# A change to a kernel

A Trainium2 kernel in raw Bass. Each change is traced through the code before it is run; then its result is given, and at the end why.

## The inputs

From the reference program:

~~~python
kernel_name = 'mk_recurrent_d1_jaxref_r2_96d178'
~~~

The reference program's inputs, by name, type and shape:

~~~text
L0_attn_x: float32 [8, 1024, 512]
L0_attn_local_qkv_w: float32 [512, 384]
L0_attn_sparse_qkv_w: float32 [512, 384]
L0_attn_memory_bank: float32 [64, 128]
L0_attn_memory_proj_w: float32 [512, 128]
L0_attn_mem_out_w: float32 [256, 128]
L0_attn_mem_out_b: float32 [128]
L0_attn_pred_in_w: float32 [512, 128]
L0_attn_pred_in_b: float32 [128]
L0_attn_pred1_w: float32 [128, 256]
L0_attn_pred1_b: float32 [256]
L0_attn_pred2_w: float32 [256, 128]
L0_attn_pred2_b: float32 [128]
L0_attn_warboss_w: float32 [512, 512]
L0_attn_warboss_b: float32 [512]
L0_ffn_w1: float32 [512, 2048]
L0_ffn_b1: float32 [2048]
L0_ffn_w2: float32 [2048, 512]
L0_ffn_b2: float32 [512]
~~~

## The kernel

This version passes the check below. Parts that the changes do not touch are left out, as marked.

~~~python
from contextlib import ExitStack
from dataclasses import dataclass
import concourse.bass as bass
from concourse import mybir
F32 = mybir.dt.float32
F32R = mybir.dt.float32r
I32 = mybir.dt.int32
ALU = mybir.AluOpType
ACT = mybir.ActivationFunctionType
AX_X = mybir.AxisListType.X
P = 128
B, S, D = 8, 1024, 512
HD, MEM = 128, 64
WIDTH = 2048
KT = D // P
HALF = 512
TILES = S // P
HTILES = HALF // P
CH = WIDTH // P
TOPK = max(1, int(S * 0.1))
ROUNDS = (TOPK + 7) // 8
ROUNDS_S = (TOPK // 2 + 7) // 8
STEPS = 2 + (2 * ROUNDS - 1) + (2 * ROUNDS_S - 1) + 2
SCALE = HD ** -0.5
EPS = 1e-5
LOWEST, HIGHEST = -3.0e38, 3.0e38
RSQRT_SEED = float(0x5F3759DF)
NEWTON = 3
WARM = 60
MP, PI, QL, QS, KL, KS, VL, VS = range(8)
JOBS = ["mp", "pi", "ql", "ms", "p1a", "p1b", "qs", "kl", "wt", "ks", "p2",
        "tr0", "tr1", "tr2", "tr3", "mo", "v0", "v1", "v2", "v3"]
VALUES = ["v0", "v1", "v2", "v3"]
FIRST_JOBS = ["mp", "pi", "ql", "ms", "p1a", "p1b", "qs", "kl", "ks", "v0", "v1", "wt", "tr0", "p2", "tr1", "mo",
              "tr2", "tr3", "v2", "v3"]
BANKS = 6
BANK_SHIFT = 4
HALVES = 2 * B
LAST = HALVES - 1
U_KS, U_KL, U_VL, U_VS = 0, 2, 4, 6
T_QL, T_QS, T_MEM, T_PRED = range(4)
def jobs(n):
    return FIRST_JOBS if n == 0 else JOBS
ORDER = [(n, name) for n in range(HALVES) for name in jobs(n) if n < LAST or name[:2] != "tr"]
PLACE = {job: KT + i for i, job in enumerate(ORDER)}
OF_PLACE = {p: job for job, p in PLACE.items()}
def product(nc, out, w_hi, w_lo, x_hi, x_lo, first, last):
    nc.tensor.matmul(out, w_hi, x_hi, start=first, stop=False)
    nc.tensor.matmul(out, w_hi, x_lo, start=False, stop=False)
    return nc.tensor.matmul(out, w_lo, x_hi, start=False, stop=last)
def build(nc, x, w, out):
    xnT_d = nc.dram_tensor("xnT_scratch", [2 * B, P, KT, 2, HALF], F32)
    kv_d = nc.dram_tensor("kv_scratch", [B, P, 8, 2, HALF], F32)
    tile_d = nc.dram_tensor("tile_scratch", [B * TILES, P, 2, 4, P], F32)
    ffn_d = nc.dram_tensor("ffn_scratch", [CH, P, 2, 2, D], F32)
    with ExitStack() as outer:
        def sb(name, shape, dt):
            return outer.enter_context(nc.sbuf_tensor(name, shape, dt))
        def sem(name):
            return outer.enter_context(nc.semaphore(name))
        ident = sb("ident", [P, P], F32)
        ww_hi = sb("ww_hi", [P, KT, D], F32R)
        with nc.sbuf_tensor("ww_raw", [P, KT, D], F32) as ww_raw:
# ... lines 64 to 70 left out
        with nc.sbuf_tensor("ffn", [P, 2, 2, D], F32R) as ffn:
            pass
        shared = Shared(
# ... lines 74 to 76 left out
            scores=outer.enter_context(nc.psum_tensor("scores", [P, S], F32)),
# ... lines 78 to 83 left out
        first = stage1(nc, outer, x, w, xnT_d, kv_d, tile_d, ffn_d, shared)
# ... lines 85 to 87 left out
            def _(sp):
                first.sync(sp)
                second.sync(sp)
            @block.gpsimd
            def _(pool):
                first.gpsimd(pool)
                second.gpsimd(pool)
            @block.scalar
            def _(act):
                first.scalar(act)
                second.scalar(act)
            @block.vector
            def _(dve):
                first.vector(dve)
                second.vector(dve)
            @block.tensor
            def _(pe):
                first.tensor(pe)
                second.tensor(pe)
# ... lines 107 to 158 left out
    def sc(self):
        return self.early[:, 0, :]
    def larger(self):
        return self.early[:, 1, 0:S // 2]
    def smaller(self):
        return self.early[:, 1, S // 2:S]
    def prob(self, i):
        return self.early[:, 2 + i, :]
    def top_l(self):
        return self.ranks[:, 0:8 * ROUNDS]
    def top_s(self):
        return self.ranks[:, 104:105 + 8 * ROUNDS_S]
    def ranked(self):
        return self.ranks[:, 168:169 + 8 * ROUNDS_S]
    def scalars(self):
        kth, nms, mxl, nml = (self.ranks[:, 232:233], self.ranks[:, 234:236], self.ranks[:, 236:237],
                              self.ranks[:, 238:239])
        return kth, nms, mxl, nml, self.ranks[:, 240:242], self.ranks[:, 242:244]
HI, LOW = 0, 1
W1, W2 = 0, 1
def stage1(nc, outer, x, w, xnT_d, kv_d, tile_d, ffn_d, shared):
# ... lines 180 to 182 left out
    scores = shared.scores
    kv_st, tiles_st = shared.kv_st, shared.tiles_st
    XP, PIN, WT = range(3)
    LO = ["xp", "pin", "gelu", "wt"]
    LOW_OF = {"mp": "xp", "pi": "pin", "wt": "wt"}
    KV_SLOT = {"ks": 0, "kl": 1}
    SM_LOADS, BIAS_LOADS = 4, 5
    MIXING_AT, MIXING_BEHIND = (2, 3, 4, 5), "v3"
    FFN_AT = {True: "ks", False: "qs"}
    CONSTS = 3
    with ExitStack() as ctx:
        def sb(name, shape, dt):
            return ctx.enter_context(nc.sbuf_tensor(name, shape, dt))
        def sem(name):
            return outer.enter_context(nc.semaphore(name))
        kv_out = sb("kv_out", [P, 4, 2, HALF], F32R)
        tiles_out = sb("tiles_out", [P, HTILES, 2, 4, P], F32R)
        wp_s = sb("wp_s", [P, 2, KT, 8 * P], F32R)
        wp_hi, wp_lo = wp_s[:, HI, :, :], wp_s[:, LOW, :, :]
        sm_hi = sb("sm_hi", [P, 6, P], F32R)
        sm_lo = sb("sm_lo", [P, 6, P], F32R)
# ... lines 204 to 217 left out
        we = sb("we", [P, HTILES, 2, MEM], F32)
        wp = tiles_out[:, :, :, :, :].rearrange("p t i s n -> p t (i s n)").bitcast(F32)
        ffn = shared.ffn
        small = shared.small
# ... lines 222 to 228 left out
        ps = ctx.enter_context(nc.psum_tensor("ps1", [P, BANKS, 512], F32))
        mp_in = sem("mp_in")
        w_in = [sem(f"w_in{k}") for k in range(KT)]
        ww_in = sem("ww_in")
        sm_in = sem("sm_in")
        bias_in = sem("bias_in")
        rows_in = sem("rows_in")
        ffn_in = sem("ffn_in")
        ffn_h = sem("ffn_h")
        ffn_l = sem("ffn_l")
        ffn_st = sem("ffn_st")
        kv_l = sem("kv1_l")
        v_step = sem("v_step")
        tiles_l = sem("tiles_l")
        consts = sem("consts")
        w_h = sem("w_h")
        w_split = sem("w_split")
        sm_split = sem("sm_split")
        bkT_ps = sem("bkT_ps")
        bkT_out = sem("bkT_out")
        bkT_split = sem("bkT_split")
        bm_ps = sem("bm_ps")
        bm_out = sem("bm_out")
        bm_split = sem("bm_split")
        x_in = sem("x_in")
        x0_in = [sem(f"x0_in{t}") for t in range(HTILES)]
# ... lines 255 to 270 left out
        def done(n, name):
            return PLACE[n, name] + 1
        def bank(n, name):
            return (PLACE[n, name] + BANK_SHIFT) % BANKS
        def bank_free(n, name):
            p = PLACE[n, name]
            return p - BANKS + 1 if p >= BANKS else None
        def lo(n, name):
            return n * len(LO) + LO.index(name) + 1
        def first(n):
            return n == 0
        def sync(sp):
# ... lines 283 to 293 left out
            def column(name):
                return w[name].rearrange("(p a) -> p a", a=1)
# ... lines 296 to 308 left out
            sp.dma_start(half_bias[:, :], w["warboss_b"].partition_broadcast(P)).then_inc(rows_in, 16)
            sp.dma_start(shared.ww_raw[:, :, :], w["warboss_w"].rearrange("(k p) n -> p k n", p=P)).then_inc(ww_in, 16)
            def load_ffn(chunk):
                raw = ffn[:, :, LOW, :].bitcast(F32)
                sp.dma_start(raw[:, W1, :].rearrange("p (k n) -> p k n", n=P),
                             w["w1"].rearrange("(k p) n -> p k n", p=P)[:, :, bass.ds(chunk * P, P)])\
                    .then_inc(ffn_in, 16)
                sp.dma_start(raw[:, W2, :], w["w2"].rearrange("(c p) n -> p c n", p=P)
                             [:, bass.ds(chunk, 1), :].rearrange("p c n -> p (c n)")).then_inc(ffn_in, 16)
            load_ffn(0)
            def first_tile():
                sp.wait_ge(kv_st, 32 * (LAST - 2))
                sp.wait_ge(tiles_st, 16 * (LAST - 2))
                sp.dma_start(shared.tl0[:, :, :, :].bitcast(F32).rearrange("p i s n -> p (i s n)"),
                             tile_d[0, :, :, :, :].rearrange("p i s n -> p (i s n)")).then_inc(shared.tl0_first, 16)
                sp.dma_start(shared.ks[:, :, :, :].bitcast(F32).rearrange("p u s n -> p (u s n)"),
                             kv_d[0, :, U_KS:U_KS + 2, :, :].rearrange("p u s n -> p (u s n)"))\
                    .then_inc(shared.ks_first, 16)
            def first_local():
                sp.dma_start(shared.kl[:, :, :, :].bitcast(F32).rearrange("p u s n -> p (u s n)"),
                             kv_d[0, :, U_KL:U_KL + 2, :, :].rearrange("p u s n -> p (u s n)"))\
                    .then_inc(shared.kl_first, 16)
            def first_slot():
                sp.wait_ge(job_done, done(LAST - 1, "v3"))
                sp.wait_ge(xnT_st, 16 * LAST)
                sp.dma_start(xnT[:, 0, :, :, :].bitcast(F32).rearrange("p k s n -> p (k s n)"),
                             xnT_d[0, :, :, :, :].rearrange("p k s n -> p (k s n)")).then_inc(shared.xnT_first, 16)
                sp.dma_start(shared.tl1[:, :, :, :].bitcast(F32).rearrange("p i s n -> p (i s n)"),
                             tile_d[1, :, :, :, :].rearrange("p i s n -> p (i s n)")).then_inc(shared.tl1_first, 16)
                sp.dma_start(shared.w10[:, :, :].bitcast(F32).rearrange("p s n -> p (s n)"),
                             ffn_d[0, :, W1, :, :].rearrange("p s n -> p (s n)")).then_inc(shared.w10_first, 16)
                sp.dma_start(shared.w12[:, :, :].bitcast(F32).rearrange("p s n -> p (s n)"),
                             ffn_d[2, :, W1, :, :].rearrange("p s n -> p (s n)")).then_inc(shared.w12_first, 16)
            def first_ffn():
                for to, of, ready in ((shared.w11[:, :, :], ffn_d[1, :, W1, :, :], shared.w11_first),
                                      (shared.w20[:, :, :], ffn_d[0, :, W2, :, :], shared.w20_first)):
                    sp.dma_start(to.bitcast(F32).rearrange("p s n -> p (s n)"),
                                 of.rearrange("p s n -> p (s n)")).then_inc(ready, 16)
            def steps(b):
                for hh in range(2):
                    n = 2 * b + hh
                    def load_half():
                        sp.wait_ge(xn_ready, n + 2)
                        sp.dma_start(xin[:, :, :],
                                     x[bass.ds(b + 1, 1), hh * HALF:(hh + 1) * HALF, :]
                                     .rearrange("a (t p) d -> p (a t) d", p=P)).then_inc(x_in, 16)
                    if n < LAST - 1:
                        load_half()
                    if n == LAST:
                        first_slot()
                    sp.wait_ge(xlo_ready, KT * (n + 1))
                    sp.dma_start(xnT_d[bass.ds(n, 1), :, :, :, :].rearrange("a p k s n -> p (a k s) n"),
                                 xnT[:, hh, :, :, :].bitcast(F32).rearrange("p k s n -> p (k s) n")).then_inc(xnT_st, 16)
                    def store_kv(first_slot):
                        own = slice(first_slot, first_slot + 2)
                        sp.dma_start(kv_d[bass.ds(b, 1), :, :, :, :]
                                     .rearrange("a p (u h) s n -> p (a u) h (s n)", h=2)[:, own, hh, :],
                                     kv_out[:, own, :, :].bitcast(F32).rearrange("p u s n -> p u (s n)")).then_inc(kv_st, 16)
                    if n == LAST - 2:
                        first_tile()
                    if n == LAST - 1:
                        first_local()
                    def store_ffn():
                        sp.wait_ge(ffn_l, n + 1)
                        sp.dma_start(ffn_d[bass.ds(n, 1), :, :, :, :].rearrange("a p i s n -> p (a i s n)"),
                                     ffn[:, :, :, :].bitcast(F32).rearrange("p i s n -> p (i s n)")).then_inc(ffn_st, 16)
                    if not first(n):
                        store_ffn()
                    sp.wait_ge(kv_l, 6 * n + 2)
                    store_kv(0)
                    def store_tiles():
                        sp.wait_ge(tiles_l, 4 * n + 4)
                        sp.dma_start(tile_d[bass.ds(n * HTILES, HTILES), :, :, :, :]
                                     .rearrange("t p i s n -> p t (i s n)"),
                                     tiles_out[:, :, :, :, :].bitcast(F32).rearrange("p t i s n -> p t (i s n)"))\
                            .then_inc(tiles_st, 16)
                    if first(n):
                        store_ffn()
                        store_tiles()
                    sp.wait_ge(ffn_st, 16 * n + 16)
                    if n < LAST:
                        load_ffn(n + 1)
                    else:
                        first_ffn()
                    if not first(n):
                        store_tiles()
                    sp.wait_ge(kv_l, 6 * n + 6)
                    store_kv(2)
            for b in range(B):
                steps(b)
            sp.wait_ge(xnT_st, 16 * 2 * B)
        def gpsimd(pool):
            pool.memset(sm[MEM:P, 6, :], 0.0).then_inc(consts, 1)
            pool.wait_ge(consts, 1)
            pool.memset(ident[:, :], 0.0).then_inc(consts, 1)
            pool.wait_ge(consts, 2)
            pool.affine_select(out=ident[:, :], in_=ident[:, :], compare_op=ALU.not_equal, fill=1.0,
                               base=0, pattern=[[-1, P]], channel_multiplier=1).then_inc(consts, 1)
            def left(value, hi, ready):
                pool.tensor_tensor(value, value.bitcast(F32), hi.bitcast(F32), ALU.subtract).then_inc(ready, 1)
            def steps(b):
                for hh in range(2):
                    n = 2 * b + hh
                    slots = {"ql": T_QL, "qs": T_QS, "kl": "kl", "ks": "ks", "p2": T_PRED, "mo": T_MEM,
                             "v0": 0, "v1": 1, "v2": 2, "v3": 3}
                    for name in (name for name in jobs(n) if name in slots):
                        slot = slots[name]
                        pool.wait_ge(bank_read, done(n, name))
                        if name in ("kl", "ks"):
                            left(kv_out[:, KV_SLOT[name], LOW, :], kv_out[:, KV_SLOT[name], HI, :], kv_l)
                        elif name in VALUES:
                            c = slice(P * slot, P * (slot + 1))
                            high, low = kv_out[:, 2:4, HI, c], kv_out[:, 2:4, LOW, c]
                            done_steps = 2 * (HTILES * n + slot)
                            nc.gpsimd.tensor_tensor(low.bitcast(F32), high.bitcast(F32), low.bitcast(F32), ALU.add)\
                                .then_inc(v_step, 1)
                            pool.wait_ge(v_step, done_steps + 1)
                            nc.gpsimd.tensor_copy(high, low.bitcast(F32)).then_inc(v_step, 1)
                            pool.wait_ge(v_step, done_steps + 2)
                            left(low, high, kv_l)
                        else:
                            left(tiles_out[:, :, LOW, slot, :], tiles_out[:, :, HI, slot, :], tiles_l)
                        if name == FFN_AT[first(n)]:
                            pool.wait_ge(ffn_h, n + 1)
                            left(ffn[:, :, LOW, :], ffn[:, :, HI, :], ffn_l)
            for b in range(B):
                steps(b)
        def scalar(act):
            def weights(k):
                act.wait_ge(w_in[k], 32)
                nc.scalar.activation(wp_hi[:, k, 2 * P:8 * P], wp[:, k, 2 * P:8 * P], ACT.Copy).then_inc(w_h, 1)
            def tokens(k):
                act.wait_ge(job_done, k + 1)
                nc.scalar.activation(xnT[:, 0, k, HI, :], ps[:, (k + BANK_SHIFT) % BANKS, :], ACT.Copy).then_inc(bank_read, 1)
            for t in (1, 3):
                act.dma_start(xin[:, t, :], x[0, t * P:(t + 1) * P, :]).then_inc(x0_in[t], 16)
# ... lines 445 to 453 left out
            def steps(b):
                for hh in range(2):
                    n = 2 * b + hh
                    for name in jobs(n):
# ... lines 458 to 469 left out
                            for t in range(HTILES):
                                last = nc.scalar.activation(we[:, t, 0, :], mscore[:, t, :], ACT.Exp,
                                                            bias=nmx[:, t:t + 1], accum_out=esum[:, t:t + 1])
                        elif name in ("p1a", "p1b"):
                            c = int(name == "p1b")
                            last = nc.scalar.activation(gelu[:, c, :], src, ACT.Gelu, bias=b_p1[:, c:c + 1])
                        elif name in ("ql", "qs", "p2", "mo"):
                            if name == "ql":
                                if first(n):
                                    act.wait_ge(w_first, 1)
                                    act.wait_ge(w_split, 5)
                                else:
                                    act.wait_ge(tiles_st, 16 * n)
                            slot = {"ql": T_QL, "qs": T_QS, "p2": T_PRED, "mo": T_MEM}[name]
                            value = tiles_out[:, :, LOW, slot, :].bitcast(F32)
                            high = tiles_out[:, :, HI, slot, :]
                            src = src.rearrange("p (t n) -> p t n", n=P)
                            if name in ("p2", "mo"):
                                bias = b_p2 if name == "p2" else b_mo
                                nc.scalar.activation(value, src, ACT.Identity, bias=bias[:, :])
                                last = nc.scalar.activation(high, src, ACT.Identity, bias=bias[:, :])
                            else:
                                nc.scalar.activation(value, src, ACT.Copy)
                                last = nc.scalar.activation(high, src, ACT.Copy)
                        elif name in ("kl", "ks"):
                            if name == "kl":
                                if not first(n):
                                    act.wait_ge(kv_st, 32 * n)
                            nc.scalar.activation(kv_out[:, KV_SLOT[name], LOW, :].bitcast(F32), src, ACT.Copy)
                            last = nc.scalar.activation(kv_out[:, KV_SLOT[name], HI, :], src, ACT.Copy)
                        elif name in VALUES:
                            c = slice(P * int(name[1]), P * int(name[1]) + P)
                            last = nc.scalar.activation(kv_out[:, 2:4, :, c].bitcast(F32),
                                                        src.rearrange("p (s h n) -> p h s n", s=2, h=2), ACT.Copy)
                        else:
                            k = int(name[2])
                            if k == 0:
                                act.wait_ge(xlo_ready, KT * (n + 1))
                                if not first(n):
                                    act.wait_ge(xnT_st, 16 * n)
                            last = nc.scalar.activation(xnT[:, 1 - hh, k, HI, :], src, ACT.Copy)
                        last.then_inc(bank_read, 1)
                        if (n, name) == (0, "mp"):
# ... lines 513 to 521 left out
                        if name == MIXING_BEHIND and n in MIXING_AT:
                            k = MIXING_AT.index(n)
                            act.wait_ge(ww_in, 16)
                            nc.scalar.activation(ww_hi[:, k, :], shared.ww_raw[:, k, :], ACT.Copy).then_inc(ww_h, 1)
                        if (n, name) == (LAST - 1, "qs"):
                            act.wait_ge(shared.ss_done, 1)
                            nc.scalar.activation(shared.sc(), scores[:, :], ACT.Copy, scale=SCALE)\
                                .then_inc(shared.sc_ready, 1)
                        if (n, name) == (LAST, "pi"):
                            act.wait_ge(shared.nml_ready, 1)
                            nc.scalar.activation(shared.prob(0), scores[:, :], ACT.Exp, bias=nml[:, :], scale=SCALE,
                                                 accum_out=sums[:, 0:1]).then_inc(shared.el_ready, 1)
                            act.wait_ge(shared.nms_ready, 1)
                            nc.scalar.activation(shared.prob(1), shared.sc(), ACT.Exp, bias=nms[:, 0:1])\
                                .then_inc(shared.es_ready, 1)
                        if (n, name) == (LAST, "mo"):
                            act.wait_ge(shared.invl_ready, 1)
                            nc.scalar.activation(shared.prob(0), shared.prob(0), ACT.Copy, scale=inv[:, 0:1])\
                                .then_inc(shared.pl_ready, 1)
                        if name == FFN_AT[first(n)]:
                            act.wait_ge(ffn_in, 32 * n + 32)
                            nc.scalar.activation(ffn[:, :, HI, :], ffn[:, :, LOW, :].bitcast(F32), ACT.Copy)\
                                .then_inc(ffn_h, 1)
            for b in range(B):
                steps(b)
        def vector(dve):
            def subtract(out, value, hi):
                return nc.vector.tensor_tensor(out, value, hi.bitcast(F32), ALU.subtract)
            def layer_norm_parts(n):
                if not first(n):
                    nc.vector.sem_clear(ln_step)
                if not first(n):
                    dve.wait_ge(x_in, 16 * n)
                step = [0]
                def link(ins):
                    ins.then_inc(ln_step, 1)
                    step[0] = step[0] + 1
                    dve.wait_ge(ln_step, step[0])
# ... lines 560 to 584 left out
            def layer_norm(n):
                for _ in layer_norm_parts(n):
                    pass
# ... lines 588 to 593 left out
            for k in range(KT):
                dve.wait_ge(bank_read, k + 1)
                subtract(xnT[:, 0, k, LOW, :], ps[:, (k + BANK_SHIFT) % BANKS, :], xnT[:, 0, k, HI, :])\
                    .then_inc(xlo_ready, 1)
            def low_weights(m, size):
                c = slice(m * P, (m + size) * P)
                subtract(wp_lo[:, :, c], wp[:, :, c], wp_hi[:, :, c]).then_inc(w_split, 1)
            dve.wait_ge(w_h, 1 + KT)
            low_weights(QL, 1)
            low_weights(QS, 1)
            def small_weights():
                dve.wait_ge(sm_in, 16 * SM_LOADS)
                dve.wait_ge(consts, CONSTS)
                nc.vector.tensor_copy(sm_hi[:, :, :], sm[:, 0:6, :]).then_inc(sm_split, 1)
                dve.wait_ge(sm_split, 1)
                subtract(sm_lo[:, :, :], sm[:, 0:6, :], sm_hi[:, :, :]).then_inc(sm_split, 1)
            top_l, top_s, ranked = shared.top_l(), shared.top_s(), shared.ranked()
            larger, smaller, step = shared.larger(), shared.smaller(), shared.step
            def first_search():
                done = [1]
                def count(ins):
                    ins.then_inc(step, 1)
                    done[0] += 1
                    return done[0]
# ... lines 618 to 623 left out
                for r in range(ROUNDS):
                    own = slice(8 * r, 8 * r + 8)
                    dve.wait_ge(step, l_step)
                    l_step = count(nc.vector.max(top_l[:, own], larger[:, :]))
                    if r < ROUNDS_S:
                        own_s = slice(1 + 8 * r, 9 + 8 * r)
                        dve.wait_ge(step, s_step)
                        s_step = count(nc.vector.max(top_s[:, own_s], smaller[:, :]))
                    if r < ROUNDS - 1:
                        dve.wait_ge(step, l_step)
                        l_step = count(nc.vector.match_replace(larger[:, :], top_l[:, own], larger[:, :], LOWEST))
                    if r < ROUNDS_S - 1:
                        dve.wait_ge(step, s_step)
# ... lines 637 to 650 left out
            def steps(b):
                for hh in range(2):
# ... lines 653 to 676 left out
                    part = ps[:, bank(n, "ms"), :].rearrange("p (t i m) -> p t i m", i=2, m=MEM)
                    nc.vector.tensor_copy(mscore[:, :, :], part[:, :, 1, :]).then_inc(ms_step, 1)
                    dve.wait_ge(ms_step, 2 * n + 1)
                    nc.vector.tensor_tensor(mscore[:, :, :], mscore[:, :, :], part[:, :, 0, :], ALU.add)\
# ... lines 681 to 719 left out
                    for k in range(KT):
                        dve.wait_ge(bank_read, done(n, f"tr{k}"))
                        subtract(xnT[:, 1 - hh, k, LOW, :], ps[:, bank(n, f"tr{k}"), :],
                                 xnT[:, 1 - hh, k, HI, :]).then_inc(xlo_ready, 1)
                    if first(n):
                        dve.wait_ge(rows_in, 16 * 2)
# ... lines 726 to 737 left out
        def tensor(pe):
            def transposes(k, bk):
                for t in range(HTILES):
                    last = nc.tensor.transpose(ps[:, bk, t * P:(t + 1) * P], xn[:, t, k * P:(k + 1) * P],
                                               ident[:, :])
                return last
# ... lines 744 to 746 left out
            def first_transposes(t, k):
                return nc.tensor.transpose(ps[:, (k + BANK_SHIFT) % BANKS, t * P:(t + 1) * P], xn[:, t, k * P:(k + 1) * P], ident[:, :])
# ... lines 749 to 776 left out
            def bank_projection():
                pe.wait_ge(bkT_split, 1)
                pe.wait_ge(sm_split, 2)
                product(nc, scores[:, 0:P], bkT_s[:, 0, :, :], bkT_s[:, 1, :, :], sm_hi[:, 1, :],
                        sm_lo[:, 1, :], True, True).then_inc(bm_ps, 1)
            def first_scores(slot, keys, ready):
                tl0 = shared.tl0
                for j in range(2):
                    last = product(nc, scores[:, j * 512:(j + 1) * 512], tl0[:, HI, slot, :], tl0[:, LOW, slot, :],
                                   keys[:, j, HI, :], keys[:, j, LOW, :], True, True)
                last.then_inc(ready, 1)
# ... lines 788 to 877 left out
def stage2(nc, outer, x, xnT_d, kv_d, tile_d, ffn_d, shared, out):
# ... lines 879 to 881 left out
    HC = CH // HTILES
    BC = 2 * CH
    W1_RING, W2_RING, TL_RING = 2, 4, 4
    kv_st, tiles_st = shared.kv_st, shared.tiles_st
    SLOTS = B * TILES
    CHUNKS = HALVES * CH
    with ExitStack() as ctx:
        def sb(name, shape, dt):
            return ctx.enter_context(nc.sbuf_tensor(name, shape, dt))
        def sem(name):
            return outer.enter_context(nc.semaphore(name))
# ... lines 893 to 914 left out
        hid = ctx.enter_context(nc.psum_tensor("hid", [P, HALF], F32))
        o = ctx.enter_context(nc.psum_tensor("o", [P, D], F32))
        acc = ctx.enter_context(nc.psum_tensor("acc", [P, HTILES, D], F32))
# ... lines 918 to 948 left out
        R_SUMS, R_GATE = 1, 4
        R_MAX, R_INVERSE = (5, 2, 5, 3), (6, 3, 6, 4)
        R_MIX_EVEN, R_MIX_ODD = 1, (None, 5, None, 7)
        def known_first(v, least):
            return v < least
        def mixed_of(m):
            return pT[:, 0, :] if m == SLOTS - 1 else mixed[:, m % 3, :]
        def h_of(C, c):
            if C >= CHUNKS - 2:
                return xnT[:, 0, c % 2, HI, :], xnT[:, 0, c % 2, LOW, :]
            return h_hi[:, c % 2, :], h_lo[:, c % 2, :]
        def head_raw():
            return pT[:, 0, :]
        def last_tanh(t):
            return sc[t // 2][:, (t % 2) * D:(t % 2 + 1) * D]
        def residual_of(m):
            return {SLOTS - 2: larger, SLOTS - 1: smaller}[m] if m >= SLOTS - 2 else xin[:, m % 2, :]
        def sync(sp):
            def load_w1(C, c):
                if C >= CHUNKS:
                    return
                sp.wait_ge(f1_done, C - W1_RING + 1)
                sp.dma_start(w1[c % W1_RING].bitcast(F32).rearrange("p s n -> p (s n)"),
                             ffn_d[c % CH, :, W1, :, :].rearrange("p s n -> p (s n)"))\
                    .then_inc(w1_in[c % W1_RING], 16)
            def load_w2(C, c):
                if C >= CHUNKS:
                    return
                if not known_first(C, W2_RING):
                    sp.wait_ge(f2_done, C - W2_RING + 1)
                sp.dma_start(w2[c % W2_RING].bitcast(F32).rearrange("p s n -> p (s n)"),
                             ffn_d[c % CH, :, W2, :, :].rearrange("p s n -> p (s n)"))\
                    .then_inc(w2_in[c % W2_RING], 16)
            def load_kv(unit, src):
                sp.dma_start(units[unit][:, :, :, :].bitcast(F32).rearrange("p u s n -> p (u s n)"),
                             kv_d[bass.ds(src, 1), :, unit:unit + 2, :, :]
                             .rearrange("a p u s n -> p (a u s n)")).then_inc(kv_in[unit], 16)
            def load_xn(h, parity, src):
                if not known_first(h, 2):
                    sp.wait_ge(f1_done, CH * (h - 1))
                for k in range(KT):
                    sp.dma_start(xnT[:, parity, k, :, :].bitcast(F32).rearrange("p s n -> p (s n)"),
                                 xnT_d[bass.ds(src, 1), :, k, :, :].rearrange("a p s n -> p (a s n)"))\
                        .then_inc(xnT_in[parity][k], 16)
            def load_tl(m, T, src):
                if not known_first(m, TL_RING):
                    sp.wait_ge(mix_done, m - TL_RING + 1)
                sp.dma_start(tl[T % TL_RING][:, :, :, :].bitcast(F32).rearrange("p i s n -> p (i s n)"),
                             tile_d[bass.ds(src, 1), :, :, :, :].rearrange("a p i s n -> p (a i s n)"))\
                    .then_inc(tl_in[T % TL_RING], 16)
            def load_x(m):
                b, T = m // TILES, m % TILES
                if m >= SLOTS - 2:
                    sp.wait_ge(masked, SLOTS)
                elif not known_first(m, 2):
                    sp.wait_ge(fin_ready, m - 1)
                ready = xr_last[T % 2] if m >= SLOTS - 2 else xr_in[T % 2]
                sp.dma_start(residual_of(m), x[b, T * P:(T + 1) * P, :]).then_inc(ready, 16)
            def store(m):
                b, T = m // TILES, m % TILES
                if m < SLOTS - HTILES:
                    sp.wait_ge(fin_ready, m + 1)
                else:
                    sp.wait_ge(fin_last, m + 1 + HTILES - SLOTS)
                sp.dma_start(out[b, T * P:(T + 1) * P, :], gate[:, T % HTILES, :]).then_inc(out_st[T % HTILES], 16)
            def slot(m):
                b, T, F = m // TILES, m % TILES, m - 1
                C = c = HC * F
                nb = b + 1
                def finished():
                    if not known_first(m, 5):
                        store(m - 5)
                    if not known_first(m, 3):
                        load_x(m - 3)
                    if m + 2 < SLOTS:
                        load_tl(m + 2, T + 2, m + 2)
# ... lines 1025 to 1027 left out
                if T == 0 and b < B:
                    sp.wait_ge(pv_done, m - 1)
                    load_kv(U_VL, b)
                if m > 1:
                    load_w1(C + 2, c + 2)
                    load_w2(C + 3, c + 3)
                if F % TILES == 1:
                    load_xn(2 * (F // TILES) + 1, 1, 2 * (F // TILES) + 1)
                if F % TILES == HTILES + 1 and F // TILES < B - 1:
                    load_xn(2 * (F // TILES) + 2, 0, 2 * (F // TILES) + 2)
                load_w1(C + 3, c + 3)
                if m == 1:
                    sp.wait_ge(tiles_st, 16 * HALVES)
                    load_w2(1, 1)
                    sp.wait_ge(kv_st, 32 * HALVES)
                    load_kv(U_VL, 0)
                    load_tl(2, 2, 2)
                    load_w2(2, 2)
                    load_w2(3, 3)
                if T == TILES - 1 and nb < B:
                    sp.wait_ge(sl_done, m + 1)
                    load_kv(U_KL, nb)
                load_w2(C + 4, c + 4)
                if T % 2 == 1:
                    finished()
# ... lines 1053 to 1063 left out
            for m in range(1, SLOTS + 1):
                slot(m)
            for m in (SLOTS - 2, SLOTS - 1):
                load_x(m)
# ... lines 1068 to 1071 left out
        def scalar(act):
            def sparse_scores(m, parity):
                act.wait_ge(ss_done, m + 1)
                if not known_first(m, 2):
                    act.wait_ge(masked, m - 1)
                nc.scalar.activation(sc[parity], scores[:, :], ACT.Copy, scale=SCALE).then_inc(sc_ready, 1)
            def chunk(C, c):
                act.wait_ge(f1_done, C + 1)
                if not known_first(C, 2):
                    act.wait_ge(h_l, C - 1)
                    if C < CHUNKS - 2:
                        act.wait_ge(f2_done, C - 1)
                bias = b1[:, c % CH:c % CH + 1]
                src = o if C == 1 else hid
                nc.scalar.activation(h32[:, c % 2, :], src[:, :], ACT.Relu, bias=bias)
                nc.scalar.activation(h_of(C, c)[0], src[:, :], ACT.Relu, bias=bias).then_inc(h_h, 1)
            def transposed(g, t):
# ... lines 1089 to 1092 left out
                for j in range(2):
                    if not known_first(i, 1):
                        act.wait_ge(pT_l, 2 * i - 1 + j)
                    c = slice(j * 512, (j + 1) * 512)
                    nc.scalar.activation(pT[:, j, :], scores[:, c], ACT.Copy)
                    nc.scalar.activation(pT_s[:, j * HTILES:(j + 1) * HTILES, HI, t, :],
                                         scores[:, c].rearrange("p (t n) -> p t n", n=P), ACT.Copy)\
                        .then_inc(pT_h, 1)
            def head_out(g, head):
                act.wait_ge(pv_done, g + 1)
                act.wait_ge(pT_l, 4 * g + 4)
                nc.scalar.activation(head_raw(), o[:, :], ACT.Copy).then_inc(at_h, 1)
            def gates(m, t):
                act.wait_ge(sum_ready, m + 1)
                if not known_first(m, 1):
                    act.wait_ge(gate_ready, m)
                nc.scalar.activation(th[:, :], gate[:, t, :], ACT.Tanh,
                                     scale=0.5).then_inc(tanh_ready, 1)
            def sparse_probabilities(m, own):
                act.wait_ge(invs_ready, m + 1)
                nc.scalar.activation(prob[own], prob[own], ACT.Copy, scale=inv[:, 1:2]).then_inc(ps_ready, 1)
            def sparse_exponents(m, T):
                act.wait_ge(nms_ready, m + 1)
                nc.scalar.activation(prob[1 + T % 2], sc[T % 2], ACT.Exp,
                                     bias=nms[:, T % 2:T % 2 + 1]).then_inc(es_ready, 1)
            def local_exponents(m):
                act.wait_ge(nml_ready, m + 1)
                nc.scalar.activation(prob[0], scores[:, :], ACT.Exp, bias=nml[:, :], scale=SCALE,
                                     accum_out=sums[:, 0:1]).then_inc(el_ready, 1)
            def local_probabilities(m):
                act.wait_ge(invl_ready, m + 1)
                nc.scalar.activation(prob[0], prob[0], ACT.Copy, scale=inv[:, 0:1])\
                    .then_inc(pl_ready, 1)
            def slot(m):
                T, F = m % TILES, m - 1
                C = c = HC * F
# ... lines 1129 to 1159 left out
            C = c = HC * last
# ... lines 1161 to 1174 left out
        def gpsimd(pool):
            def lo(out_, value, hi_, ready):
                return nc.gpsimd.tensor_tensor(out_, value, hi_.bitcast(F32), ALU.subtract).then_inc(ready, 1)
            def chunk(C, c):
                pool.wait_ge(h_h, C + 1)
                high, low = h_of(C, c)
                lo(low, h32[:, c % 2, :], high, h_l)
            def transposed(g, t):
                i = 2 * g + t
                for j in range(2):
                    pool.wait_ge(pT_h, 2 * i + j + 1)
                    half = slice(j * HTILES, (j + 1) * HTILES)
                    lo(pT_s[:, half, LOW, t, :], pT[:, j, :].rearrange("p (t n) -> p t n", n=P),
                       pT_s[:, half, HI, t, :], pT_l)
            def head_out(g, head):
                pool.wait_ge(at_h, g + 1)
                at, second = head_raw()[:, 0:2 * P], head_raw()[:, 2 * P:4 * P]
                nc.gpsimd.tensor_tensor(at, at, second, ALU.add).then_inc(at_step, 1)
                pool.wait_ge(at_step, 2 * g + 1)
                nc.gpsimd.tensor_copy(at_hi[:, head, :], at).then_inc(at_step, 1)
                pool.wait_ge(at_step, 2 * g + 2)
                lo(at_lo[:, head, :], at, at_hi[:, head, :], at_l)
            def residual(m):
                t = m % HTILES
                pool.wait_ge(gate_ready, m + 1)
                pool.wait_ge(mix_ready, m + 1)
                nc.gpsimd.tensor_tensor(gate[:, t, :], gate[:, t, :], mixed_of(m), ALU.mult)\
                    .then_inc(prod_ready, 1)
                pool.wait_ge(prod_ready, m + 1)
                pool.wait_ge(xr_in[m % 2], 8 * (m - m % 2) + 16)
                nc.gpsimd.tensor_tensor(gate[:, t, :], gate[:, t, :], residual_of(m), ALU.add)\
                    .then_inc(fin_ready, 1)
            def slot(m):
                C = c = HC * (m - 1)
# ... lines 1209 to 1227 left out
        def vector(dve):
            def apply_threshold(m, T):
                dve.wait_ge(step, 1 + STEPS * (T + 1))
                dve.wait_ge(es_ready, m + 1)
                nc.vector.scalar_tensor_tensor(out=prob[1 + T % 2], in0=sc[T % 2], scalar=kth[:, :],
                                               in1=prob[1 + T % 2], op0=ALU.is_ge, op1=ALU.mult,
                                               accum_out=sums[:, 1:2]).then_inc(masked, 1)
                dve.wait_ge(masked, m + 1)
                nc.vector.reciprocal(inv[:, 1:2], sums[:, 1:2]).then_inc(invs_ready, 1)
            def sums_of_half(h, tiles=range(HTILES)):
                for t in tiles:
                    if t < HTILES - 1:
                        dve.wait_ge(ffn_done, (HTILES - 1) * h + t + 1)
                    else:
                        dve.wait_ge(f2_done, CH * (h + 1))
                    if not known_first(h, 1):
                        dve.wait_ge(out_st[t], 16 * h)
                    nc.vector.tensor_tensor(gate[:, t, :], acc[:, t, :], b2[:, :], ALU.add).then_inc(sum_ready, 1)
            def gates(m, t):
                dve.wait_ge(tanh_ready, m + 1)
                nc.vector.scalar_tensor_tensor(out=gate[:, t, :], in0=th[:, :], scalar=1.0, in1=gate[:, t, :],
                                               op0=ALU.add, op1=ALU.mult).then_inc(gate_ready, 1)
            def mix(m):
                dve.wait_ge(mix_done, m + 1)
                if not known_first(m, 3) and m < SLOTS - 1:
                    dve.wait_ge(prod_ready, m - 2)
                nc.vector.scalar_tensor_tensor(out=mixed_of(m), in0=o[:, :], scalar=0.5, in1=half_bias[:, :],
                                               op0=ALU.mult, op1=ALU.add).then_inc(mix_ready, 1)
            def full_max(m):
                dve.wait_ge(sl_done, m + 1)
                nc.vector.tensor_reduce(mxl[:, :], scores[:, :], AX_X, ALU.max).then_inc(nml_step, 1)
                dve.wait_ge(nml_step, m + 1)
                nc.vector.tensor_scalar(nml[:, :], mxl[:, :], -SCALE, None, ALU.mult).then_inc(nml_ready, 1)
            def full_inverse(m):
                dve.wait_ge(el_ready, m + 1)
                nc.vector.reciprocal(inv[:, 0:1], sums[:, 0:1]).then_inc(invl_ready, 1)
# ... lines 1264 to 1266 left out
                def count(ins):
                    ins.then_inc(step, 1)
                    done[0] += 1
                    return done[0]
# ... lines 1271 to 1312 left out
            def slot(m):
                T = m % TILES
                apply_threshold(m - 1, (T - 1) % TILES)
                if T == 0:
                    nc.vector.sem_clear(step)
                    nc.vector.memset(top_s[:, 0:1], HIGHEST).then_inc(step, 1)
                    dve.wait_ge(step, 1)
                search(m, T)
# ... lines 1321 to 1345 left out
        def tensor(pe):
            def f1(C, c, h):
                r, parity = c % W1_RING, (c // CH) % 2
                if C == 0:
                    pe.wait_ge(shared.bank_read, PLACE[LAST, "p2"] + 1)
                    pe.wait_ge(shared.w10_first, 16)
                    pe.wait_ge(shared.xnT_first, 16)
                elif C == 1:
                    pe.wait_ge(shared.bank_read, PLACE[LAST, "mo"] + 1)
                    pe.wait_ge(shared.w11_first, 16)
                elif C == 2:
# ... lines 1357 to 1370 left out
            def f2(C, c, h, tiles=range(HTILES)):
# ... lines 1372 to 1378 left out
                for t in tiles:
# ... lines 1380 to 1386 left out
                    elif c % CH == CH - 1:
                        last.then_inc(ffn_done, 1)
            def head_scores(r, slot, unit, done):
                for j in range(2):
                    last = product(nc, scores[:, j * 512:(j + 1) * 512], tl[r][:, HI, slot, :],
                                   tl[r][:, LOW, slot, :], units[unit][:, j, HI, :], units[unit][:, j, LOW, :],
                                   True, True)
                last.then_inc(done, 1)
            def transposes(own):
                for j in range(TILES):
                    last = nc.tensor.transpose(scores[:, j * P:(j + 1) * P], prob[own][:, j * P:(j + 1) * P],
                                               ident[:, :])
                last.then_inc(tr_done, 1)
# ... lines 1400 to 1413 left out
            def mix(m, r):
                n = slice((r % 2) * P, (r % 2 + 1) * P)
                for j in range(2):
                    product(nc, o[:, :], at_hi[:, j, n], at_lo[:, j, n], ww_hi[:, j, :], ww_lo[:, j, :],
                            j == 0, False)
                for j in (T_MEM, T_PRED):
                    last = product(nc, o[:, :], tl[r][:, HI, j, :], tl[r][:, LOW, j, :], ww_hi[:, j, :],
                                   ww_lo[:, j, :], False, j == T_PRED)
                last.then_inc(mix_done, 1)
            def sparse_scores(m, T, b):
                r = T % TL_RING
                if m == 1:
                    pe.wait_ge(shared.tl1_first, 16)
                else:
                    pe.wait_ge(tl_in[r], 16 * (m // TL_RING) + (16 if r > 1 else 0))
                if T == 0:
                    pe.wait_ge(kv_in[U_KS], 16 * b)
                head_scores(r, T_QS, U_KS, ss_done)
            def slot(m):
                b, T, F = m // TILES, m % TILES, m - 1
                C, c = HC * F, HC * (F % TILES)
# ... lines 1435 to 1520 left out
def program(nc, ins, out):
    names = {n.removeprefix("L0_attn_").removeprefix("L0_ffn_"): a for n, a in ins.items()}
    build(nc, names["x"], names, out)
_OUT = ((B, S, D), "float32")
_ORDER = ["L0_attn_x", "L0_attn_local_qkv_w", "L0_attn_sparse_qkv_w", "L0_attn_memory_bank",
# ... lines 1526 to 1528 left out
def kernel(**inputs):
# ... lines 1530 to 1535 left out
    for name in _ORDER:
        a = _np.ascontiguousarray(inputs[name])
        arrays[f"in_{name}"] = a
        args[name] = nc.dram_tensor(f"in_{name}", a.shape, _mybir.dt.from_np(a.dtype), kind="ExternalInput").ap()
    shape, dtype = _OUT
    out = nc.dram_tensor("out_0", shape, _mybir.dt.from_np(_np.dtype(dtype)), kind="ExternalOutput").ap()
# ... lines 1542 to 1545 left out
~~~

## The check

Each version is built for the chip and then run in the instruction-level simulator with its race detector on. The run must end, and the outputs must be finite and agree with the reference within bounds. A version can fail by a data race, a semaphore race, a deadlock, NaN or inf, wrong values, a read of memory that it has not written, or a refusal by the build. The simulator fills memory that was never written with NaN and refuses most reads of bytes that still belong to an earlier tile. The race detector takes semaphore waits and drains, with what follows from them, as order. Queue order serves between TensorE's matmuls and transposes, except in the row-tile case below; on another engine it does not order a compute instruction's write after an earlier compute instruction's read, whatever the distance. It also counts as data races, when nothing orders them, two engines on one PSUM bank and 32-partition quadrant, reads included; two matmuls from different row tiles of one tiling mode into one bank and quadrant; and two Pool instructions in which different Q7 cores both read or both write the same 16 partitions, the cores being counted from each operand's start partition. A wait on an engine's compute instruction covers its earlier compute instructions. Most reads of SBUF or PSUM bytes last written under another tensor's name are refused, padding included.

## Change 1, to the kernel above

~~~diff
--- before.py
+++ after.py
@@ -318,7 +318,7 @@
             load_ffn(0)
             def first_tile():
                 sp.wait_ge(kv_st, 32 * (LAST - 2))
-                sp.wait_ge(tiles_st, 16 * (LAST - 2))
+                sp.wait_ge(tiles_st, 16 * (LAST - 2) + 48)
                 sp.dma_start(shared.tl0[:, :, :, :].bitcast(F32).rearrange("p i s n -> p (i s n)"),
                              tile_d[0, :, :, :, :].rearrange("p i s n -> p (i s n)")).then_inc(shared.tl0_first, 16)
                 sp.dma_start(shared.ks[:, :, :, :].bitcast(F32).rearrange("p u s n -> p (u s n)"),
@@ -372,26 +372,35 @@
                         sp.wait_ge(ffn_l, n + 1)
                         sp.dma_start(ffn_d[bass.ds(n, 1), :, :, :, :].rearrange("a p i s n -> p (a i s n)"),
                                      ffn[:, :, :, :].bitcast(F32).rearrange("p i s n -> p (i s n)")).then_inc(ffn_st, 16)
-                    if not first(n):
+                    def store_first_tiles(slot):
+                        own = slice(slot, slot + 2)
+                        for part in (HI, LOW):
+                            sp.dma_start(tile_d[bass.ds(n * HTILES, HTILES), :, part, own, :]
+                                         .rearrange("t p i n -> p t (i n)"),
+                                         tiles_out[:, :, part, own, :].bitcast(F32).rearrange("p t i n -> p t (i n)"))\
+                                .then_inc(tiles_st, 16)
+                    if first(n):
+                        sp.wait_ge(tiles_l, 2)
+                        store_first_tiles(0)
+                    else:
                         store_ffn()
                     sp.wait_ge(kv_l, 6 * n + 2)
                     store_kv(0)
-                    def store_tiles():
-                        sp.wait_ge(tiles_l, 4 * n + 4)
-                        sp.dma_start(tile_d[bass.ds(n * HTILES, HTILES), :, :, :, :]
-                                     .rearrange("t p i s n -> p t (i s n)"),
-                                     tiles_out[:, :, :, :, :].bitcast(F32).rearrange("p t i s n -> p t (i s n)"))\
-                            .then_inc(tiles_st, 16)
                     if first(n):
                         store_ffn()
-                        store_tiles()
+                        sp.wait_ge(tiles_l, 4)
+                        store_first_tiles(2)
                     sp.wait_ge(ffn_st, 16 * n + 16)
                     if n < LAST:
                         load_ffn(n + 1)
                     else:
                         first_ffn()
                     if not first(n):
-                        store_tiles()
+                        sp.wait_ge(tiles_l, 4 * n + 4)
+                        sp.dma_start(tile_d[bass.ds(n * HTILES, HTILES), :, :, :, :]
+                                     .rearrange("t p i s n -> p t (i s n)"),
+                                     tiles_out[:, :, :, :, :].bitcast(F32).rearrange("p t i s n -> p t (i s n)"))\
+                            .then_inc(tiles_st, 16)
                     sp.wait_ge(kv_l, 6 * n + 6)
                     store_kv(2)
             for b in range(B):
@@ -428,7 +437,7 @@
                             left(low, high, kv_l)
                         else:
                             left(tiles_out[:, :, LOW, slot, :], tiles_out[:, :, HI, slot, :], tiles_l)
-                        if name == FFN_AT[first(n)]:
+                        if name == FFN_AT[n < 2]:
                             pool.wait_ge(ffn_h, n + 1)
                             left(ffn[:, :, LOW, :], ffn[:, :, HI, :], ffn_l)
             for b in range(B):
@@ -479,8 +488,10 @@
                                     act.wait_ge(w_first, 1)
                                     act.wait_ge(w_split, 5)
                                 else:
-                                    act.wait_ge(tiles_st, 16 * n)
+                                    act.wait_ge(tiles_st, 16 * n + (48 if n > 1 else 16))
                             slot = {"ql": T_QL, "qs": T_QS, "p2": T_PRED, "mo": T_MEM}[name]
+                            if (n, name) == (1, "p2"):
+                                act.wait_ge(tiles_st, 64)
                             value = tiles_out[:, :, LOW, slot, :].bitcast(F32)
                             high = tiles_out[:, :, HI, slot, :]
                             src = src.rearrange("p (t n) -> p t n", n=P)
@@ -538,7 +549,7 @@
                             act.wait_ge(shared.invl_ready, 1)
                             nc.scalar.activation(shared.prob(0), shared.prob(0), ACT.Copy, scale=inv[:, 0:1])\
                                 .then_inc(shared.pl_ready, 1)
-                        if name == FFN_AT[first(n)]:
+                        if name == FFN_AT[n < 2]:
                             act.wait_ge(ffn_in, 32 * n + 32)
                             nc.scalar.activation(ffn[:, :, HI, :], ffn[:, :, LOW, :].bitcast(F32), ACT.Copy)\
                                 .then_inc(ffn_h, 1)
@@ -1037,7 +1048,7 @@
                     load_xn(2 * (F // TILES) + 2, 0, 2 * (F // TILES) + 2)
                 load_w1(C + 3, c + 3)
                 if m == 1:
-                    sp.wait_ge(tiles_st, 16 * HALVES)
+                    sp.wait_ge(tiles_st, 16 * HALVES + 48)
                     load_w2(1, 1)
                     sp.wait_ge(kv_st, 32 * HALVES)
                     load_kv(U_VL, 0)
~~~

### Trace

1. The hunks in order.
 - `first_tile`: the wait on `tiles_st` becomes `16 * (LAST - 2) + 48`.
 - SP `steps`: for n = 0 the single tile store becomes four DMAs. HI and LOW of slots 0–1 follow `tiles_l` 2, and HI and LOW of slots 2–3 follow `tiles_l` 4, each adding 16 to `tiles_st`. For n > 0 `store_tiles` is written inline.
 - Pool and ACT: the FFN split uses `FFN_AT[n < 2]`, so n = 1 moves from "qs" to "ks" (`ffn`, `ffn_in`, `ffn_h`, `ffn_l`).
 - ACT "ql": waits `tiles_st` 32 at n = 1 and 16n + 48 above that. A new wait for 64 stands at (1, "p2").
 - stage2 m == 1: waits `16 * HALVES + 48`.

2. Totals on `tiles_st`. HALVES = 16 and LAST = 15. n = 0 adds 64 and every later half adds 16.
 - After half n the total is 64 + 16n. Before "ql" of n = 2 it is 80, and the wait is 32 + 48 = 80. For n = 8 both are 176. For n = 15 both are 288.
 - `first_tile` runs on SP at n = 13, before that half's tile store. Halves 0..12 give 64 + 192 = 256, and the wait is 208 + 48 = 256.
 - stage2: 64 + 240 = 304, and 256 + 48 = 304.
 - The constants agree exactly, and none is out of reach. `first_slot` reads `tile_d[1]` later on SP, behind the `first_tile` wait.

3. Do `tiles_l` 2 and 4 stand for the right slots? Pool walks FIRST_JOBS and adds to `tiles_l` for ql, qs, p2, mo in that order; kl, ks and the values go to `kv_l`. Count 2 is therefore T_QL = 0 and T_QS = 1. Count 4 adds T_PRED = 3 and T_MEM = 2. `store_first_tiles(0)` takes slots 0:2 and `(2)` takes 2:4, so every stored byte is finished. Pool reads HI after `bank_read`, which ACT raises after writing HI, so the `tiles_l` wait also covers ACT's writes.

4. Operand shapes. `tile_d` is [64, P, 2, 4, P]. Indexing tiles 0:4, `part`, `own` leaves [4, 128, 2, 128], rearranged to [128, 4, 256]; the last two dims are adjacent (512 B each) and merge. `tiles_out[:, :, part, own, :]` gives [128, 4, 2, 128], then [128, 4, 256]. The SBUF partition is dim 0, with later steps inside the row. The bitcast gives F32 on both sides, so there is no cast on an SP DMA. Each DMA has 512 runs of 1 KiB, 32 per engine, far below the descriptor limit. HI and LOW are module names defined above stage1. The four DMAs cover parts {0,1} × slots {0..3} once each, which is the layout later read as `tl0[:, HI, slot, :]`.

5. Overlap inside n = 0. While the first pair reads slots 0–1, ACT writes slots 3 and 2 for p2 and mo, and Pool writes LOW of those. The byte sets are disjoint: each [t, part] run of 512 elements splits at element 256. ACT's next writes to slots 0–1 come at n = 1.

6. Rewrites at n = 1. ACT "ql" writes slot 0 in both parts, then "qs" writes slot 1, behind `tiles_st` 32. p2 writes slot 3 behind 64, and mo follows it on the same queue. At 64 all four DMAs have landed, because the half-1 store needs `tiles_l` 8, which needs p2 itself. That wait is exact. Pool's LOW writes follow `bank_read`, behind the same waits.

7. Is the wait for 32 exact? On SP the second pair follows `tiles_l` 4, which can come long before ACT reaches (1, "ql"), since mo precedes tr2, tr3, v2, v3. No wait on `tiles_st` stands between the pairs. Up to four DMAs can thus be in flight when ACT tests ≥ 32. The Trainium skill on DMA warns that DMAs sharing one semaphore can fill each other's counts, each of the 16 engines posting its own +1. On silicon the margin is only timing: the first pair is issued earlier, before `store_kv(0)` and the FFN store. Whether the check objects depends on how it orders DMAs of one issuing queue.

8. Printed code that bears on this: ACT at tr0 of n waits `xlo_ready` KT(n+1), then `xnT_st` 16n. SP issues xnT store n after `xlo_ready` KT(n+1) too, so stores n−1 and n may both be outstanding at that wait. Between them SP waits on `ffn_st`, `kv_l`, `xn_ready` and others, and never on `xnT_st`. An order between those stores comes only from the `ffn_st` wait covering the earlier xnT DMA of the same queue, or from increments of one queue being taken in order. Under either reading, DMAs of the SP queue are counted in issue order. Then the first 32 on `tiles_st` belong to the slot 0–1 pair and the wait is met by those alone. If they were not ordered, the `xnT_st` wait would already be refused. This supports the new wait under the check, though the silicon hazard of step 7 stays as a residual risk.

9. Could the early wait on `tiles_l` 2 stall SP for ever? At n = 0 SP has already issued the constant loads and `load_ffn(0)`, and `load_half` for x. Pool's qs needs ACT's qs, which needs PE and weights. The loads for `wp` and the small weights precede `steps` as far as printed. Nothing up to qs at n = 0 waits for an SP act placed after this point: ql waits `w_first` and `w_split` 5, whose full chain is partly in left-out lines. The old code's next SP wait was `kv_l` 2, i.e. later jobs kl and ks, so the new wait asks for something already implied. No cycle appears.

10. FFN at n = 1. `load_ffn(1)` is issued on SP at n = 0 after `ffn_st` 16; `ffn_l` 1 comes from Pool after ks, and `tiles_l` 4 after mo. ACT at (1, "ks") waits `ffn_in` 64, which arrives without anything from half 1. Pool waits `ffn_h` 2 after its own ks and raises `ffn_l` 2. SP `store_ffn` for n = 1 waits `ffn_l` 2 and then `kv_l` 8, both reached once ks is processed. ACT continues to p2, whose wait for 64 needs only DMAs issued in half 0. At n = 2 the key returns to "qs": `ffn_in` 96 needs `load_ffn(2)`, issued at n = 1 after `ffn_st` 32 and before the tile store. ACT and Pool switch at the same n, so the counts stay paired.

11. Is `ffn` rewritten too early? `load_ffn(n + 1)` follows `ffn_st` 16n + 16, which is all ffn stores so far. The HI write at (1, "ks") follows `ffn_in` 64, issued behind that wait. Both closed.

12. Weighing. Totals, slots, shapes, rewrites and queue progress all hold. The riskiest new access is ACT's (1, "ql") write to slot 0 of `tiles_out` against the first pair of stores, closed by `act.wait_ge(tiles_st, 16 * n + (48 if n > 1 else 16))` as long as DMAs of the SP queue count in issue order, as the `xnT_st` wait suggests. Should that fail, the first report would be a semaphore race at that wait. The forecast is a pass, with that reservation.

Verdict before the run: it passes the check (chance of passing: 70 in 100).

### Result

The version failed with a semaphore race.

~~~text
SemaphoreRace: Activation (I-4336) waits for semaphore $102 tiles_st >= 32, which can be met by SP (I-85) (incremented it to 16), SP (I-86) (incremented it to 32) and also by SP (I-92) (incremented it to 48), SP (I-93) (incremented it to 64): on hardware the wait may pass after either.
~~~

## Trying a fix

Step 7 found it: Activation's `tiles_st >= 32` counts SP I-85 and I-86, while I-92 and I-93 are ordered after neither that wait nor those increments. Step 8's queue-order argument does not hold here. A repair must order the second pair after the first pair's completion.

~~~diff
--- before.py
+++ after.py
@@ -390,4 +390,5 @@
                         store_ffn()
                         sp.wait_ge(tiles_l, 4)
+                        sp.wait_ge(tiles_st, 32)
                         store_first_tiles(2)
                     sp.wait_ge(ffn_st, 16 * n + 16)
~~~

SP now issues the second pair only after both DMAs of the first have completed, so the increments to 48 and 64 follow those that Activation's wait for 32 counts. SP's own wait comes before the second pair, and the first pair needs nothing further to finish, so no deadlock arises. Totals stay 64, 80 and onward. The remaining risk is a fault hidden behind this report, perhaps in the moved FFN split at n = 1. Chance of passing: 88 in 100.

The patched version passed the check.

The run confirms that one wait between the pairs removes the race; the patched version was not run on a chip. This cures the fault: the count of 32 now belongs to the first pair alone. The try's "must" is too strict: the rule also allows an order after Activation's wait, and a semaphore of its own for the second pair would keep its increments out of the count. SP gives up the overlap of the two pairs, and whatever it issues next also stands behind that wait. The split of the store and the earlier waits on `tiles_st` stay. The moved FFN split passed with the rest, not alone.

## Why change 1 failed

Among DMA increments of equal size, as here, one that a wait did not count is safe only if ordered after the wait or after the increments counted; the second pair's were neither. Before, the next tile store needed `tiles_l`, hence ACT past its `tiles_st` wait. By the Trainium skill on DMA a chip can be harmed: eight fast engines finishing all four DMAs supply 32 while a slow one still reads slots 0–1.

The trace in hindsight. Step 7 found the fault: "Up to four DMAs can thus be in flight when ACT tests ≥ 32." Step 8 closed it wrongly with "Under either reading, DMAs of the SP queue are counted in issue order", an inference about the checker from passing code.

Step 8 had itself named the other explanation and did not separate the two. After xnT store n−1, SP issues the FFN store and waits `sp.wait_ge(ffn_st, 16 * n + 16)`, with that half's n, before the next xnT store. By the strongly ordered increments that the Trainium skill describes on its DMA page, that wait covers the earlier store, since both span 128 partitions and so use all 16 engines. Hence stores n−1 and n are never both outstanding, and step 8's claim that they may be is false.

In the failing version the same wait stands only after the second pair, so nothing comparable separated the pairs; the patched version puts a completion wait there. Step 12 rested on step 8. The totals in step 2 and the descriptor counts in step 4 recount correctly.

To carry over. When DMAs add to one semaphore in several groups, as after the split of a store, check for each partial-count wait that no later group can be issued before the earlier one is known complete, unless the wait itself comes first. If a neighbouring semaphore seems to get away with it, look for the wait that orders its DMAs before inferring any queue order.
